# A change to a kernel

A Trainium2 kernel in Tile for eight cores. Each change is traced through the code before it is run; then its result is given, and at the end why.

## The inputs

From the reference program:

~~~python
kernel_name = 'mk_seq_postln_d1_jaxref_r8_254fb9'
_drawn_inputs = setup_float32
def setup_float32(seed: int=0):
    np.random.seed(seed)
    _w = jnp.asarray
    def _L0_attn_setup():
        import jax, jax.numpy as jnp
        import numpy as np
        NUM_HEADS = 16
        HIDDEN = 128
        HEAD = HIDDEN // NUM_HEADS
        key = jax.random.key(0)
        k1, k2 = jax.random.split(key)
        embeddings = jax.random.normal(k1, (4, 256, HIDDEN), dtype=jnp.float32)
        w_qkv = jax.random.normal(k2, (HIDDEN, 3 * HIDDEN), dtype=jnp.float32) * (1.0 / np.sqrt(HIDDEN))
        return {'embeddings': embeddings, 'w_qkv': w_qkv}
    _L0_attn_in = _L0_attn_setup()
    def _L0_ffn_setup():
        import jax, jax.numpy as jnp
        import numpy as np
        B, S, D = (2, 64, 128)
        E, K, I = (16, 8, 128)
        I_SH = 128
        ROUTE_SCALE = 2.826
        key = jax.random.key(0)
        ks = jax.random.split(key, 8)
        s = 0.02
        return {'x': jax.random.normal(ks[0], (B, S, D), dtype=jnp.float32), 'gate_w': jax.random.normal(ks[1], (E, D), dtype=jnp.float32) * s, 'expert_bias': jnp.zeros((E,), dtype=jnp.float32), 'w_gate': jax.random.normal(ks[2], (E, I, D), dtype=jnp.float32) * s, 'w_up': jax.random.normal(ks[3], (E, I, D), dtype=jnp.float32) * s, 'w_down': jax.random.normal(ks[4], (E, D, I), dtype=jnp.float32) * s, 'shared_gate_w': jax.random.normal(ks[5], (I_SH, D), dtype=jnp.float32) * s, 'shared_up_w': jax.random.normal(ks[6], (I_SH, D), dtype=jnp.float32) * s, 'shared_down_w': jax.random.normal(ks[7], (D, I_SH), dtype=jnp.float32) * s}
    _L0_ffn_in = _L0_ffn_setup()
    _d = {'L0_attn_embeddings': _L0_attn_in['embeddings'], 'L0_attn_w_qkv': _L0_attn_in['w_qkv'], 'L0_ffn_gate_w': _L0_ffn_in['gate_w'], 'L0_ffn_expert_bias': _L0_ffn_in['expert_bias'], 'L0_ffn_w_gate': _L0_ffn_in['w_gate'], 'L0_ffn_w_up': _L0_ffn_in['w_up'], 'L0_ffn_w_down': _L0_ffn_in['w_down'], 'L0_ffn_shared_gate_w': _L0_ffn_in['shared_gate_w'], 'L0_ffn_shared_up_w': _L0_ffn_in['shared_up_w'], 'L0_ffn_shared_down_w': _L0_ffn_in['shared_down_w']}
    _x0 = _d['L0_attn_embeddings']
    _d['L0_attn_embeddings'] = jax.random.normal(jax.random.fold_in(jax.random.key(0), 1), (8, 512, 128), dtype=_x0.dtype)
    del _x0
    return _d
def setup_float32(seed=0):
    import zlib
    import numpy as np
    out = dict(_drawn_inputs(seed))
    spreads = {'L0_ffn_expert_bias': (0.0, 0.8)}
    factors = {'L0_ffn_gate_w': 8.0,
     'L0_ffn_w_gate': 8.0,
     'L0_ffn_w_up': 8.0,
     'L0_ffn_w_down': 8.0,
     'L0_ffn_shared_gate_w': 8.0,
     'L0_ffn_shared_up_w': 8.0,
     'L0_ffn_shared_down_w': 8.0}
    for name, (base, spread) in spreads.items():
        noise = np.random.default_rng([zlib.crc32(name.encode()), seed]).standard_normal(out[name].shape)
        drawn = base * np.exp(spread * noise) if base else spread * noise
        out[name] = jnp.asarray(drawn.astype(out[name].dtype))
    for name, factor in factors.items():
        out[name] = (out[name] * factor).astype(out[name].dtype)
    return out
def setup_inputs():
    return {k: jnp.asarray(v).astype(jnp.bfloat16) for k, v in setup_float32(0).items()}
~~~

## The kernel

This version passes the check below.

~~~python
from contextlib import ExitStack
import numpy as np
import concourse.bass as bass
import concourse.tile as tile
from concourse import mybir
BF = mybir.dt.bfloat16
F32 = mybir.dt.float32
ALU = mybir.AluOpType
ACTF = mybir.ActivationFunctionType
D = 128
NB = 4
H = 16
HD = 8
E = 16
NT = 32
SCALE = 1.0 / float(np.sqrt(128.0))
ROUTE_SCALE = 2.826
EPS = 1e-5
LIM = 10.0
SENDS = ((0, 1), (2,), (3,))
def input_shard_spec():
    return {"L0_attn_embeddings": (("core_a", "core_b", "hbm"), None, None)}
def kernel(tc, ins, outs):
    nc = tc.nc
    x_in = ins["L0_attn_embeddings"]
    out = outs[0]
    with (
        tc.sbuf_pool(name="const", bufs=1) as cp,
        tc.sbuf_pool(name="work", bufs=2) as wp,
        tc.sbuf_pool(name="pexp", bufs=4) as pp,
        tc.psum_pool(name="psS", bufs=2) as psS,
        tc.psum_pool(name="psC", bufs=2) as psC,
        tc.psum_pool(name="psM", bufs=2) as psM,
        tc.tile_pool(name="dram", bufs=1, space=bass.MemoryType.DRAM) as dp,
        ExitStack() as order,
    ):
        order.enter_context(tc.manual_schedule())
        xT = cp.tile([128, 512], BF, name="xT")
        nc.sync.dma_start_transpose(out=xT[:], in_=x_in[0, :, :])
        wqkv = cp.tile([128, 3 * D], BF, name="wqkv")
        nc.scalar.dma_start(out=wqkv[:], in_=ins["L0_attn_w_qkv"][:, :])
        mask_np = np.zeros((128, 2 * H), np.float32)
        for p in range(128):
            mask_np[p, p // HD] = LIM
            mask_np[p, H + p // HD] = -LIM
        mask_t = nc.inline_tensor(mask_np, name="hmask")
        mask = cp.tile([128, 2 * H], F32, name="mask")
        nc.scalar.dma_start(out=mask[:], in_=mask_t[:, :])
        nc.scalar.preload_act_table_set("exp_and_others")
        x_tok = cp.tile([128, NB, D], BF, name="x_tok")
        gw = cp.tile([16, D], BF, name="gw")
        ebias16 = cp.tile([128, E], BF, name="ebias16")
        wT = {nm: cp.tile([128, E + 1, 128], BF, name="wT" + nm) for nm in "ugd"}
        for nm, key, skey in (
            ("u", "L0_ffn_w_up", "L0_ffn_shared_up_w"),
            ("g", "L0_ffn_w_gate", "L0_ffn_shared_gate_w"),
            ("d", "L0_ffn_w_down", "L0_ffn_shared_down_w"),
        ):
            nc.sync.dma_start_transpose(
                out=wT[nm][:, 0:E, :].rearrange("p e i -> p (e i)"),
                in_=ins[key][:, :, :].rearrange("e i d -> (e i) d"),
            )
            nc.sync.dma_start_transpose(out=wT[nm][:, E, :], in_=ins[skey][:, :])
            if nm == "u":
                nc.sync.dma_start(out=x_tok[:], in_=x_in[0, :, :].rearrange("(b p) d -> p b d", p=128))
                nc.sync.dma_start(out=gw[:], in_=ins["L0_ffn_gate_w"][:, :])
                nc.sync.dma_start(out=ebias16[:], in_=ins["L0_ffn_expert_bias"][:].partition_broadcast(128))
        zt = cp.tile([128, 128], BF, name="zt")
        nc.vector.memset(zt[:], 0.0)
        idf = cp.tile([128, 128], F32, name="idf")
        idb = cp.tile([128, 128], BF, name="idb")
        mhalf = cp.tile([128, 1], F32, name="mhalf")
        nc.gpsimd.memset(idf[:], 1.0)
        nc.gpsimd.affine_select(
            out=idf[:], in_=idf[:], pattern=[[-1, 128]], compare_op=ALU.is_equal,
            fill=0.0, base=0, channel_multiplier=1,
        )
        nc.vector.tensor_copy(out=idb[:], in_=idf[:])
        nc.vector.memset(mhalf[:], -0.5)
        vaug = cp.tile([128, NB, H, HD + 1], BF, name="vaug")
        nc.vector.memset(vaug[:], 1.0)
        warm = psM.tile([128, 128], F32, tag="m", name="warm")
        def warmup(n):
            for i in range(n):
                nc.tensor.matmul(warm[:], lhsT=zt[:], rhs=zt[:], start=True, stop=True)
        warmup(20)
        q_ps = psC.tile([128, 512], F32, tag="c", name="q_ps")
        nc.tensor.matmul(q_ps[:, 0:128], lhsT=wqkv[:, 0:D], rhs=xT[:, 0:128], start=True, stop=True)
        k_ps = psS.tile([128, 512], F32, tag="S", name="k_ps")
        nc.tensor.matmul(k_ps[:], lhsT=wqkv[:, D:2 * D], rhs=xT[:], start=True, stop=True)
        q2_ps = psC.tile([128, 512], F32, tag="c", name="q2_ps")
        nc.tensor.matmul(q2_ps[:, 128:512], lhsT=wqkv[:, 0:D], rhs=xT[:, 128:512], start=True, stop=True)
        v_ps = psM.tile([128, NB, D], F32, tag="m", name="v_ps")
        for b in range(NB):
            nc.tensor.matmul(v_ps[:, b, :], lhsT=xT[:, b * 128:(b + 1) * 128], rhs=wqkv[:, 2 * D:3 * D], start=True, stop=True)
        kT = cp.tile([128, 512], BF, name="kT")
        qT = cp.tile([128, 512], BF, name="qT")
        kTm = [cp.tile([128, 512], BF, name=f"kTm{h}") for h in range(H)]
        def clip(dst, src):
            nc.vector.tensor_scalar(dst, src, LIM, -LIM, ALU.min, ALU.max)
        def kmask(h, src=None, eng=None):
            (eng or nc.vector).tensor_scalar(
                kTm[h][:], (kT if src is None else src)[:], mask[:, h:h + 1], mask[:, H + h:H + h + 1], ALU.min, ALU.max
            )
        clip(qT[:, 0:128], q_ps[:, 0:128])
        kmask(0, k_ps)
        nc.scalar.activation(kT[:], k_ps[:], ACTF.Copy)
        kmask(1)
        gwT = cp.tile([128, 16], F32, name="gwT")
        ebias = cp.tile([128, E], F32, name="ebias")
        x1 = [cp.tile([128, D], F32, name=f"x1_{b}") for b in range(NB)]
        x1T = cp.tile([128, 512], BF, name="x1T")
        uc = [cp.tile([128, E, 128], BF, name=f"uc{b}") for b in range(3)]
        us = {b: cp.tile([128, E, 128], BF, name=f"us{b}") for b in range(3)}
        cb = [cp.tile([128, E, 128], BF, name=f"cb{b}") for b in range(2)]
        widths = [len(g) * D + (2 if 0 in g else 0) for g in SENDS]
        mine = [cp.tile([128, w], BF, name=f"mine{k}") for k, w in enumerate(widths)]
        every = [cp.tile([128, 8, w], BF, name=f"every{k}") for k, w in enumerate(widths)]
        amax = cp.tile([128, 2], F32, name="amax")
        ones = cp.tile([128, 1], BF, name="ones")
        nc.gpsimd.memset(ones[:], 1.0)
        cdram = dp.tile([2, E, 128], BF, name="cdram")
        S_tiles, P_tiles, ctxs = {}, {}, {}
        def emit_S(n, gap=0):
            b, t = divmod(n, 8)
            S = psS.tile([128, 2, NB, 128], F32, tag="S", name="S")
            S_tiles[n] = S
            for ii in range(2):
                for kb in range(NB):
                    nc.tensor.matmul(
                        S[:, ii, kb, :], lhsT=kTm[2 * t + ii][:, kb * 128:(kb + 1) * 128],
                        rhs=qT[:, b * 128:(b + 1) * 128], start=True, stop=True,
                    )
                if ii == 0:
                    warmup(gap)
        def emit_exp(n):
            P = pp.tile([128, 2, NB, 128], BF, tag="P", name="P")
            P_tiles[n] = P
            nc.scalar.activation(P[:], S_tiles[n][:], ACTF.Exp, scale=SCALE)
        def emit_ctx(n):
            b, t = divmod(n, 8)
            if t == 0:
                ctxs[b] = psC.tile([128, H, HD + 1], F32, tag="c", name="ctx")
            P = P_tiles.pop(n)
            for ii in range(2):
                for kb in range(NB):
                    nc.tensor.matmul(
                        ctxs[b][:, 2 * t + ii, :], lhsT=P[:, ii, kb, :], rhs=vaug[:, kb, 2 * t + ii, :],
                        start=(t == 0 and ii == 0 and kb == 0),
                        stop=(t == 7 and ii == 1 and kb == NB - 1),
                        skip_group_check=True,
                    )
        st_ = {}
        def rstd_of(mv):
            ve = wp.tile([128, 1], F32, tag="ve", name="ve")
            nc.gpsimd.tensor_scalar(ve[:], mv[:, 1:2], EPS, None, ALU.add)
            r = wp.tile([128, 1], F32, tag="r", name="rstd")
            nc.gpsimd.tensor_tensor(r[:], ve[:], mhalf[:], ALU.pow)
            return r
        def ln1_a(b):
            ctx = ctxs[b]
            rec = wp.tile([128, H], F32, tag="rec", name="rec")
            nc.vector.reciprocal(rec[:], ctx[:, :, HD])
            at = wp.tile([128, H, HD], F32, tag="at", name="at")
            nc.vector.tensor_tensor(at[:], ctx[:, :, 0:HD], rec[:].unsqueeze(2).broadcast_to([128, H, HD]), ALU.mult)
            y = wp.tile([128, D], F32, tag="y", name="y")
            nc.vector.tensor_tensor(y[:], at[:].rearrange("p h d -> p (h d)"), x_tok[:, b, :], ALU.add)
            st = wp.tile([128, 6], F32, tag="st", name="st")
            nc.vector.bn_stats(st[:], y[:])
            mv = wp.tile([128, 2], F32, tag="mv", name="mv")
            nc.vector.bn_aggr(mv[:], st[:])
            r = rstd_of(mv)
            st_[b] = dict(y=y, mv=mv, r=r)
        def ln1_b(b):
            s = st_[b]
            nc.vector.tensor_scalar(x1[b][:], s["y"][:], s["mv"][:, 0:1], s["r"][:], ALU.subtract, ALU.mult)
        def ln1_c(b):
            xp = psM.tile([128, 128], F32, tag="m", name="xp")
            nc.tensor.transpose(xp[:], x1[b][:], idf[:])
            x1Tf = wp.tile([128, 128], F32, tag="x1Tf", name="x1Tf")
            nc.vector.tensor_copy(out=x1T[:, b * 128:(b + 1) * 128], in_=xp[:])
            nc.vector.tensor_copy(out=x1Tf[:], in_=xp[:])
            st_[b]["x1Tf"] = x1Tf
        def gate_a(b):
            gp = psM.tile([128, E], F32, tag="m", name="gp")
            nc.tensor.matmul(gp[:], lhsT=st_[b]["x1Tf"][:], rhs=gwT[:], start=True, stop=True)
            st_[b]["gp"] = gp
        def gate_b(b, silu):
            gp = st_[b]["gp"]
            s = wp.tile([128, E], F32, tag="s", name="s")
            ex = wp.tile([128, E], F32, tag="ex", name="ex")
            e1 = wp.tile([128, E], F32, tag="e1", name="e1")
            if not silu:
                gm = wp.tile([128, E], F32, tag="gm", name="gm")
                nc.vector.tensor_scalar(gm[:], gp[:], -80.0, None, ALU.max)
                nc.scalar.activation(ex[:], gm[:], ACTF.Exp, scale=-1.0)
                nc.vector.tensor_scalar_add(e1[:], ex[:], 1.0)
                nc.vector.reciprocal(s[:], e1[:])
            else:
                nc.vector.tensor_scalar_add(e1[:], gp[:], 1e-12)
                nc.scalar.activation(ex[:], e1[:], ACTF.Silu)
                rg = wp.tile([128, E], F32, tag="rg", name="rg")
                nc.vector.reciprocal(rg[:], e1[:])
                nc.vector.tensor_tensor(s[:], ex[:], rg[:], ALU.mult)
            sel = wp.tile([128, E], F32, tag="sel", name="sel")
            nc.vector.tensor_tensor(sel[:], s[:], ebias[:], ALU.add)
            m8 = wp.tile([128, 8], F32, tag="m8", name="m8")
            nc.vector.max(m8[:], sel[:])
            rep = wp.tile([128, E], F32, tag="rep", name="rep")
            nc.vector.match_replace(rep[:], m8[:], sel[:], -3.0e38)
            w = wp.tile([128, E], F32, tag="w", name="w")
            sw = wp.tile([128, 1], F32, tag="sw", name="sw")
            nc.vector.scalar_tensor_tensor(w[:], rep[:], -2.9e38, s[:], ALU.is_lt, ALU.mult, accum_out=sw[:])
            rs = wp.tile([128, 1], F32, tag="rs", name="rs")
            nc.vector.reciprocal(rs[:], sw[:])
            c = wp.tile([128, E], BF, tag="c", name="c")
            nc.vector.tensor_scalar(c[:], w[:], rs[:], ROUTE_SCALE, ALU.mult, ALU.mult)
            st_[b]["c"] = c
        def gate_dma(b):
            ct = psM.tile([16, 128], BF, tag="m", name="ct")
            nc.tensor.transpose(ct[:], st_[b]["c"][:], idb[:])
            cT = wp.tile([16, 128], BF, tag="cT", name="cT")
            nc.vector.tensor_copy(out=cT[:], in_=ct[:])
            nc.sync.dma_start(out=cdram[b, :, :], in_=cT[:])
            nc.sync.dma_start(
                out=cb[b][:], in_=cdram[b, :, :].rearrange("e t -> (e t)").partition_broadcast(128)
            )
        def gate_pe(b, half):
            cbp = psM.tile([128, 8, 128], BF, tag="m", name="cbp")
            c = st_[b]["c"]
            for i in range(8):
                e = 8 * half + i
                nc.tensor.transpose(cbp[:, i, :], c[:, e:e + 1].broadcast_to([128, 128]), idb[:])
            return cbp
        def up_mm(b, e0, n, pool, tag):
            ps = pool.tile([128, n, 128], F32, tag=tag, name="u_ps")
            for i in range(n):
                nc.tensor.matmul(
                    ps[:, i, :], lhsT=wT["u"][:, e0 + i, :], rhs=x1T[:, b * 128:(b + 1) * 128], start=True, stop=True
                )
            return ps
        up_cur = {}
        def up(b, e0, n):
            if e0 % 4 == 0:
                up_cur[b] = psM.tile([128, 4, 128], F32, tag="m", name="u_ps")
            ps = up_cur[b]
            for i in range(n):
                nc.tensor.matmul(
                    ps[:, e0 % 4 + i, :], lhsT=wT["u"][:, e0 + i, :], rhs=x1T[:, b * 128:(b + 1) * 128],
                    start=True, stop=True,
                )
            if (e0 + n) % 4 == 0:
                e1 = e0 + n - 4
                nc.vector.tensor_copy(out=us[b][:, e1:e1 + 4, :], in_=ps[:])
        def ucmul(b, half, eng):
            r = slice(8 * half, 8 * half + 8)
            eng.tensor_tensor(uc[b][:, r, :], us[b][:, r, :], cb[b][:, r, :], ALU.mult)
        uss = cp.tile([128, 384], BF, name="uss")
        def up_s():
            ps = psM.tile([128, 384], F32, tag="m", name="us_ps")
            nc.tensor.matmul(ps[:], lhsT=wT["u"][:, E, :], rhs=x1T[:, 0:384], start=True, stop=True)
            nc.vector.tensor_copy(out=uss[:], in_=ps[:])
        def gwt():
            gw_ps = psM.tile([128, 16], BF, tag="m", name="gw_ps")
            nc.tensor.transpose(gw_ps[:], gw[:], idb[0:16, 0:16])
            nc.vector.tensor_copy(out=gwT[:], in_=gw_ps[:])
            nc.vector.tensor_copy(out=ebias[:], in_=ebias16[:])
        mid = {n: [] for n in range(NT)}
        post = {n: [] for n in range(NT)}
        def qk_range():
            nc.vector.tensor_reduce(amax[:, 0:1], qT[:], mybir.AxisListType.X, ALU.max, apply_absolute_value=True)
            nc.vector.tensor_reduce(amax[:, 1:2], kT[:], mybir.AxisListType.X, ALU.max, apply_absolute_value=True)
            worst = cp.tile([128, 1], F32, name="worst")
            nc.vector.tensor_tensor(worst[:], amax[:, 0:1], amax[:, 1:2], ALU.max)
            w0 = len(SENDS[0]) * D
            nc.vector.tensor_scalar(mine[0][:, w0:w0 + 2], worst[:].broadcast_to([128, 2]), LIM, None, ALU.is_lt)
        post[0].append(lambda: clip(qT[:, 128:512], q2_ps[:, 128:512]))
        post[6].append(gwt)
        post[7].append(qk_range)
        for b in range(3):
            n0 = 8 * (b + 1)
            post[n0].append(lambda b=b: ln1_a(b))
            post[n0 + 2].append(lambda b=b: ln1_b(b))
            mid[n0 + 3].append(lambda b=b: ln1_c(b))
            mid[n0 + 4].append(lambda b=b: gate_a(b))
            post[n0 + 4].append(lambda b=b: gate_b(b, False))
            if b < 2:
                mid[n0 + 8].append(lambda b=b: gate_dma(b))
        for k in range(8):
            post[12 + k].append(lambda k=k: up(0, 2 * k, 2))
            post[20 + k].append(lambda k=k: up(1, 2 * k, 2))
        for k in range(4):
            post[28 + k].insert(0, lambda k=k: up(2, 4 * k, 4))
        post[22].append(lambda: ucmul(0, 0, nc.vector))
        post[23].append(lambda: ucmul(0, 1, nc.vector))
        post[30].append(lambda: ucmul(1, 1, nc.gpsimd))
        post[30].append(lambda: ucmul(1, 0, nc.vector))
        post[31].append(up_s)
        FF = [(b, e0) for b in range(NB) for e0 in (0, 8)]
        g_t, sg_t, h_t, y_t = {}, {}, {}, {}
        def emit_g(m):
            b, e0 = FF[m]
            g = psS.tile([128, 8, 128], F32, tag="S", name="g")
            for i in range(8):
                nc.tensor.matmul(g[:, i, :], lhsT=wT["g"][:, e0 + i, :], rhs=x1T[:, b * 128:(b + 1) * 128], start=True, stop=True)
            g_t[m] = g
        def emit_silu(m):
            sg = wp.tile([128, 8, 128], BF, tag="sg8", name="sg", bufs=4)
            nc.scalar.activation(sg[:], g_t[m][:], ACTF.Silu)
            sg_t[m] = sg
        def emit_h(m, eng):
            b, e0 = FF[m]
            h = wp.tile([128, 8, 128], BF, tag="h8", name="h", bufs=4)
            eng.tensor_tensor(h[:], sg_t[m][:], uc[b][:, e0:e0 + 8, :], ALU.mult)
            h_t[m] = h
        def emit_d(m, first=False):
            b, e0 = FF[m]
            if first:
                y_t[b] = psC.tile([128, D], F32, tag="c", name="yp")
                nc.tensor.matmul(y_t[b][:], lhsT=idf[:], rhs=x1[b][:], start=True, stop=False)
            for i in range(8):
                nc.tensor.matmul(y_t[b][:], lhsT=h_t[m][:, i, :], rhs=wT["d"][:, e0 + i, :], start=False, stop=(m == 7 and i == 7))
        hs = cp.tile([128, 512], BF, name="hs")
        def emit_ds(b, stop=True):
            nc.tensor.matmul(y_t[b][:], lhsT=hs[:, b * 128:(b + 1) * 128], rhs=wT["d"][:, E, :], start=False, stop=stop)
        def gs_mm(lo, hi):
            ps = psM.tile([128, hi - lo], F32, tag="m", name="gs_ps")
            nc.tensor.matmul(ps[:], lhsT=wT["g"][:, E, :], rhs=x1T[:, lo:hi], start=True, stop=True)
            return ps
        def ln2(b):
            z = y_t[b]
            st = wp.tile([128, 6], F32, tag="st", name="st2")
            nc.vector.bn_stats(st[:], z[:])
            mv = wp.tile([128, 2], F32, tag="mv", name="mv2")
            nc.vector.bn_aggr(mv[:], st[:])
            r = rstd_of(mv)
            st_[b] = dict(mv=mv, r=r)
            if b < 3:
                nmr = wp.tile([128, 1], F32, tag="nmr", name="nmr")
                nc.gpsimd.tensor_scalar(nmr[:], mv[:, 0:1], r[:], -1.0, ALU.mult, ALU.mult)
                st_[b]["nmr"] = nmr
        def ln2_b(b):
            k = [i for i, g in enumerate(SENDS) if b in g][0]
            j = SENDS[k].index(b)
            dst = mine[k][:, j * D:(j + 1) * D]
            if b < 3:
                nc.scalar.activation(dst, y_t[b][:], ACTF.Identity, bias=st_[b]["nmr"][:], scale=st_[b]["r"][:])
            else:
                nc.vector.tensor_scalar(dst, y_t[b][:], st_[b]["mv"][:, 0:1], st_[b]["r"][:], ALU.subtract, ALU.mult)
        emit_S(0, gap=4)
        for n in range(NT):
            emit_exp(n)
            if n == 0:
                for h in (13, 14):
                    kmask(h, eng=nc.gpsimd)
                for h in range(2, 6):
                    kmask(h)
                nc.vector.tensor_copy(
                    out=vaug[:, :, :, 0:HD], in_=v_ps[:].rearrange("p b (h d) -> p b h d", h=H)
                )
                for h in range(6, H):
                    if h not in (13, 14):
                        kmask(h)
            if n + 1 < NT:
                emit_S(n + 1, gap=4 if n == 0 else 0)
            else:
                emit_g(0)
            for f in mid[n]:
                f()
            if n >= 1:
                emit_ctx(n - 1)
            for f in post[n]:
                f()
        sgs = cp.tile([128, 512], BF, name="sgs")
        def cmul2(half, p):
            r = slice(8 * half, 8 * half + 8)
            nc.vector.tensor_tensor(uc[2][:, r, :], us[2][:, r, :], p[:], ALU.mult)
        emit_ctx(NT - 1)
        ln1_a(3)
        emit_silu(0)
        emit_g(1)
        c2 = [gate_pe(2, 0), gate_pe(2, 1)]
        cmul2(0, c2[0])
        emit_silu(1)
        ln1_b(3)
        emit_g(2)
        gs = gs_mm(0, 384)
        nc.scalar.activation(sgs[:, 0:384], gs[:], ACTF.Silu)
        cmul2(1, c2[1])
        emit_h(0, nc.gpsimd)
        ln1_c(3)
        emit_g(3)
        emit_silu(2)
        gate_a(3)
        emit_h(1, nc.vector)
        gate_b(3, True)
        emit_silu(3)
        emit_h(2, nc.gpsimd)
        emit_g(4)
        emit_d(1, first=True)
        nc.vector.tensor_tensor(hs[:, 0:384], sgs[:, 0:384], uss[:], ALU.mult)
        emit_h(3, nc.vector)
        emit_silu(4)
        emit_d(0)
        emit_ds(0)
        emit_g(5)
        s3 = psM.tile([128, 2, 128], F32, tag="m", name="s3")
        nc.tensor.matmul(s3[:, 0, :], lhsT=wT["g"][:, E, :], rhs=x1T[:, 384:512], start=True, stop=True)
        nc.tensor.matmul(s3[:, 1, :], lhsT=wT["u"][:, E, :], rhs=x1T[:, 384:512], start=True, stop=True)
        emit_silu(5)
        nc.scalar.activation(sgs[:, 384:512], s3[:, 0, :], ACTF.Silu)
        emit_h(4, nc.vector)
        ln2(0)
        emit_d(3, first=True)
        emit_g(6)
        emit_d(2)
        emit_ds(1)
        emit_silu(6)
        emit_h(5, nc.vector)
        nc.vector.tensor_tensor(hs[:, 384:512], sgs[:, 384:512], s3[:, 1, :], ALU.mult)
        ln2(1)
        emit_g(7)
        emit_silu(7)
        c3 = [gate_pe(3, 0), gate_pe(3, 1)]
        u3 = [up_mm(3, 0, 8, psS, "S")]
        ln2_b(0)
        emit_d(4, first=True)
        emit_d(5)
        emit_ds(2)
        u3.append(up_mm(3, 8, 8, psS, "S"))
        ln2_b(1)
        for k in range(2):
            hp = wp.tile([128, 8, 128], BF, tag="hp", name="hp")
            nc.vector.tensor_tensor(hp[:], sg_t[6 + k][:], u3[k][:], ALU.mult)
            h = wp.tile([128, 8, 128], BF, tag="h8", name="h", bufs=4)
            nc.vector.tensor_tensor(h[:], hp[:], c3[k][:], ALU.mult)
            h_t[6 + k] = h
            emit_d(6 + k, first=(k == 0))
            if k == 0:
                emit_ds(3, stop=False)
                ln2(2)
                ln2_b(2)
        ln2(3)
        ln2_b(3)
        order.close()
        def share(dst, sems):
            with tc.collective(replica_groups=[list(range(8))], shared_outs=[e[:] for e in dst], sems=sems) as cc:
                for k in range(len(dst)):
                    inc = cc.remote_dma_broadcast_einops(
                        dst[k][:], mine[k][:], remote_sem=cc.sems[k], repeat="R p f -> S p R f"
                    )
                    cc.wait_inc(cc.sems[k], inc, acquire=[dst[k][:]])
        ov = out.rearrange("r (b p) d -> p r b d", p=128)
        def store(src):
            for k, g in enumerate(SENDS):
                for half in range(2):
                    eng = nc.sync if half == 0 else nc.scalar
                    rs = slice(4 * half, 4 * half + 4)
                    for j, b in enumerate(g):
                        eng.dma_start(out=ov[:, rs, b, :], in_=src[k][:, rs, j * D:(j + 1) * D])
        share(every, len(SENDS))
        store(every)
        fl_ps = psM.tile([1, 8], F32, tag="m", name="fl_ps")
        nc.tensor.matmul(fl_ps[:], lhsT=ones[:], rhs=every[0][:, :, widths[0] - 2], start=True, stop=True)
        fl = cp.tile([1, 1], mybir.dt.int32, name="fl")
        with nc.allow_low_precision("a count of at most 1024"):
            nc.vector.tensor_reduce(fl[:], fl_ps[:], mybir.AxisListType.X, ALU.add)
        n_safe = nc.values_load(fl[0:1, 0:1], min_val=0, max_val=1024)
        def exact_ctx(b):
            ctxs[b] = psC.tile([128, H, HD + 1], F32, tag="c", name="ctx")
            for h in range(H):
                S = psS.tile([128, 512], F32, tag="S", name="Sx")
                nc.tensor.matmul(S[:], lhsT=qT[:, b * 128:(b + 1) * 128], rhs=kTm[h][:], start=True, stop=True)
                mx = wp.tile([128, 1], F32, tag="mx", name="mx")
                nc.vector.tensor_reduce(mx[:], S[:], mybir.AxisListType.X, ALU.max)
                nm = wp.tile([128, 1], F32, tag="nm", name="nm")
                nc.vector.tensor_scalar(nm[:], mx[:], -SCALE, None, ALU.mult)
                P = pp.tile([128, 512], BF, tag="Px", name="Px")
                nc.scalar.activation(P[:], S[:], ACTF.Exp, bias=nm[:], scale=SCALE)
                pt = psM.tile([128, NB, 128], BF, tag="m", name="pt")
                for kb in range(NB):
                    nc.tensor.transpose(pt[:, kb, :], P[:, kb * 128:(kb + 1) * 128], idb[:])
                PT = pp.tile([128, NB, 128], BF, tag="PT", name="PT")
                nc.vector.tensor_copy(out=PT[:], in_=pt[:])
                for kb in range(NB):
                    nc.tensor.matmul(
                        ctxs[b][:, h, :], lhsT=PT[:, kb, :], rhs=vaug[:, kb, h, :],
                        start=(h == 0 and kb == 0), stop=(h == H - 1 and kb == NB - 1), skip_group_check=True,
                    )
        def exact_ffn(b):
            y_t[b] = psC.tile([128, D], F32, tag="c", name="yp")
            rhs = x1T[:, b * 128:(b + 1) * 128]
            nc.tensor.matmul(y_t[b][:], lhsT=idf[:], rhs=x1[b][:], start=True, stop=False)
            for e in range(E + 1):
                gu = psS.tile([128, 2, 128], F32, tag="S", name="gu")
                nc.tensor.matmul(gu[:, 0, :], lhsT=wT["g"][:, e, :], rhs=rhs, start=True, stop=True)
                nc.tensor.matmul(gu[:, 1, :], lhsT=wT["u"][:, e, :], rhs=rhs, start=True, stop=True)
                sg = wp.tile([128, 128], BF, tag="sgx", name="sgx")
                nc.scalar.activation(sg[:], gu[:, 0, :], ACTF.Silu)
                hx = wp.tile([128, 128], BF, tag="hx", name="hx")
                nc.vector.tensor_tensor(hx[:], sg[:], gu[:, 1, :], ALU.mult)
                if e < E:
                    cbx = psM.tile([128, 128], BF, tag="m", name="cbx")
                    nc.tensor.transpose(cbx[:], st_[b]["c"][:, e:e + 1].broadcast_to([128, 128]), idb[:])
                    hc = wp.tile([128, 128], BF, tag="hcx", name="hcx")
                    nc.vector.tensor_tensor(hc[:], hx[:], cbx[:], ALU.mult)
                    hx = hc
                nc.tensor.matmul(y_t[b][:], lhsT=hx[:], rhs=wT["d"][:, e, :], start=False, stop=(e == E))
        with tc.If(n_safe != 1024):
            for w0, dst in ((0, qT), (D, kT)):
                p_ps = psS.tile([128, 512], F32, tag="S", name="p_ps")
                nc.tensor.matmul(p_ps[:], lhsT=wqkv[:, w0:w0 + D], rhs=xT[:], start=True, stop=True)
                nc.vector.tensor_copy(out=dst[:], in_=p_ps[:])
            for h in range(H):
                nc.vector.tensor_scalar(kTm[h][:], kT[:], mask[:, h:h + 1], 1.0 / LIM, ALU.mult, ALU.mult)
            for b in range(NB):
                exact_ctx(b)
                ln1_a(b)
                ln1_b(b)
                ln1_c(b)
                gate_a(b)
                gate_b(b, False)
                exact_ffn(b)
                ln2(b)
                ln2_b(b)
            again = [cp.tile([128, 8, w], BF, name=f"again{k}") for k, w in enumerate(widths)]
            share(again, len(SENDS))
            store(again)
~~~

## The check

Each version is built for the chip and then run in the instruction-level simulator with its race detector on. The run must end, and the outputs must be finite and agree with the reference within bounds. A version can fail by a data race, a semaphore race, a deadlock, NaN or inf, wrong values, a read of memory that it has not written, or a refusal by the build. The simulator fills memory that was never written with NaN and refuses most reads of bytes that still belong to an earlier tile. Tile gives a tile its slot at its first write; tiles of one tag take their slots in the order in which the code first writes them, while other ready work may be reordered; a deadlock over slots is found when the kernel is built.

## Change 1, to the kernel above

~~~diff
--- before.py
+++ after.py
@@ -62,7 +62,8 @@
             )
             nc.sync.dma_start_transpose(out=wT[nm][:, E, :], in_=ins[skey][:, :])
             if nm == "u":
-                nc.sync.dma_start(out=x_tok[:], in_=x_in[0, :, :].rearrange("(b p) d -> p b d", p=128))
+                nc.sync.dma_start(out=x_tok[:, 0:2, :], in_=x_in[0, 0:256, :].rearrange("(p b) d -> p b d", b=2))
+                nc.sync.dma_start(out=x_tok[:, 2:4, :], in_=x_in[0, 256:512, :].rearrange("(b p) d -> p b d", p=128))
                 nc.sync.dma_start(out=gw[:], in_=ins["L0_ffn_gate_w"][:, :])
                 nc.sync.dma_start(out=ebias16[:], in_=ins["L0_ffn_expert_bias"][:].partition_broadcast(128))
         zt = cp.tile([128, 128], BF, name="zt")
@@ -84,12 +85,16 @@
             for i in range(n):
                 nc.tensor.matmul(warm[:], lhsT=zt[:], rhs=zt[:], start=True, stop=True)
         warmup(20)
-        q_ps = psC.tile([128, 512], F32, tag="c", name="q_ps")
-        nc.tensor.matmul(q_ps[:, 0:128], lhsT=wqkv[:, 0:D], rhs=xT[:, 0:128], start=True, stop=True)
+        xT01 = xT[:, 0:256].rearrange("p (t b) -> p b t", b=2)
+        q_ps = psC.tile([128, 128], F32, tag="c", name="q_ps")
+        nc.tensor.matmul(q_ps[:], lhsT=wqkv[:, 0:D], rhs=xT01[:, 0, :], start=True, stop=True)
         k_ps = psS.tile([128, 512], F32, tag="S", name="k_ps")
         nc.tensor.matmul(k_ps[:], lhsT=wqkv[:, D:2 * D], rhs=xT[:], start=True, stop=True)
-        q2_ps = psC.tile([128, 512], F32, tag="c", name="q2_ps")
-        nc.tensor.matmul(q2_ps[:, 128:512], lhsT=wqkv[:, 0:D], rhs=xT[:, 128:512], start=True, stop=True)
+        k2_ps = psM.tile([128, 512], F32, tag="m", name="k2_ps")
+        nc.tensor.matmul(k2_ps[:], lhsT=wqkv[:, D:2 * D], rhs=xT[:], start=True, stop=True)
+        q2_ps = psC.tile([128, 384], F32, tag="c", name="q2_ps")
+        nc.tensor.matmul(q2_ps[:, 0:128], lhsT=wqkv[:, 0:D], rhs=xT01[:, 1, :], start=True, stop=True)
+        nc.tensor.matmul(q2_ps[:, 128:384], lhsT=wqkv[:, 0:D], rhs=xT[:, 256:512], start=True, stop=True)
         v_ps = psM.tile([128, NB, D], F32, tag="m", name="v_ps")
         for b in range(NB):
             nc.tensor.matmul(v_ps[:, b, :], lhsT=xT[:, b * 128:(b + 1) * 128], rhs=wqkv[:, 2 * D:3 * D], start=True, stop=True)
@@ -102,9 +107,9 @@
             (eng or nc.vector).tensor_scalar(
                 kTm[h][:], (kT if src is None else src)[:], mask[:, h:h + 1], mask[:, H + h:H + h + 1], ALU.min, ALU.max
             )
-        clip(qT[:, 0:128], q_ps[:, 0:128])
+        clip(qT[:, 0:128], q_ps[:])
         kmask(0, k_ps)
-        nc.scalar.activation(kT[:], k_ps[:], ACTF.Copy)
+        nc.scalar.activation(kT[:], k2_ps[:], ACTF.Copy)
         kmask(1)
         gwT = cp.tile([128, 16], F32, name="gwT")
         ebias = cp.tile([128, E], F32, name="ebias")
@@ -136,7 +141,11 @@
         def emit_exp(n):
             P = pp.tile([128, 2, NB, 128], BF, tag="P", name="P")
             P_tiles[n] = P
-            nc.scalar.activation(P[:], S_tiles[n][:], ACTF.Exp, scale=SCALE)
+            if n == 0:
+                for ii in range(2):
+                    nc.scalar.activation(P[:, ii, :, :], S_tiles[n][:, ii, :, :], ACTF.Exp, scale=SCALE)
+            else:
+                nc.scalar.activation(P[:], S_tiles[n][:], ACTF.Exp, scale=SCALE)
         def emit_ctx(n):
             b, t = divmod(n, 8)
             if t == 0:
@@ -185,20 +194,28 @@
             gp = psM.tile([128, E], F32, tag="m", name="gp")
             nc.tensor.matmul(gp[:], lhsT=st_[b]["x1Tf"][:], rhs=gwT[:], start=True, stop=True)
             st_[b]["gp"] = gp
-        def gate_b(b, silu):
-            gp = st_[b]["gp"]
+        def gate_b(b, silu, part=None):
+            if part != 1:
+                gp = st_[b]["gp"]
+                ex = wp.tile([128, E], F32, tag="ex", name="ex")
+                e1 = wp.tile([128, E], F32, tag="e1", name="e1")
+                if not silu:
+                    gm = wp.tile([128, E], F32, tag="gm", name="gm")
+                    nc.vector.tensor_scalar(gm[:], gp[:], -80.0, None, ALU.max)
+                    st_[b]["gm"] = gm
+                else:
+                    nc.vector.tensor_scalar_add(e1[:], gp[:], 1e-12)
+                    nc.scalar.activation(ex[:], e1[:], ACTF.Silu)
+                st_[b]["ex"], st_[b]["e1"] = ex, e1
+                if part == 0:
+                    return
+            ex, e1 = st_[b]["ex"], st_[b]["e1"]
             s = wp.tile([128, E], F32, tag="s", name="s")
-            ex = wp.tile([128, E], F32, tag="ex", name="ex")
-            e1 = wp.tile([128, E], F32, tag="e1", name="e1")
             if not silu:
-                gm = wp.tile([128, E], F32, tag="gm", name="gm")
-                nc.vector.tensor_scalar(gm[:], gp[:], -80.0, None, ALU.max)
-                nc.scalar.activation(ex[:], gm[:], ACTF.Exp, scale=-1.0)
+                nc.scalar.activation(ex[:], st_[b]["gm"][:], ACTF.Exp, scale=-1.0)
                 nc.vector.tensor_scalar_add(e1[:], ex[:], 1.0)
                 nc.vector.reciprocal(s[:], e1[:])
             else:
-                nc.vector.tensor_scalar_add(e1[:], gp[:], 1e-12)
-                nc.scalar.activation(ex[:], e1[:], ACTF.Silu)
                 rg = wp.tile([128, E], F32, tag="rg", name="rg")
                 nc.vector.reciprocal(rg[:], e1[:])
                 nc.vector.tensor_tensor(s[:], ex[:], rg[:], ALU.mult)
@@ -274,28 +291,28 @@
             nc.vector.tensor_tensor(worst[:], amax[:, 0:1], amax[:, 1:2], ALU.max)
             w0 = len(SENDS[0]) * D
             nc.vector.tensor_scalar(mine[0][:, w0:w0 + 2], worst[:].broadcast_to([128, 2]), LIM, None, ALU.is_lt)
-        post[0].append(lambda: clip(qT[:, 128:512], q2_ps[:, 128:512]))
+        post[0].append(lambda: clip(qT[:, 128:512], q2_ps[:]))
         post[6].append(gwt)
         post[7].append(qk_range)
         for b in range(3):
-            n0 = 8 * (b + 1)
+            n0, late = 8 * (b + 1), int(b < 2)
             post[n0].append(lambda b=b: ln1_a(b))
             post[n0 + 2].append(lambda b=b: ln1_b(b))
-            mid[n0 + 3].append(lambda b=b: ln1_c(b))
-            mid[n0 + 4].append(lambda b=b: gate_a(b))
-            post[n0 + 4].append(lambda b=b: gate_b(b, False))
+            (mid[n0 + 4] if late else post[n0 + 3]).append(lambda b=b: ln1_c(b))
+            mid[n0 + 4 + late].append(lambda b=b: gate_a(b))
+            post[n0 + 4 + late].append(lambda b=b: gate_b(b, False, part=0))
+            post[n0 + 5 + late].append(lambda b=b: gate_b(b, False, part=1))
             if b < 2:
-                mid[n0 + 8].append(lambda b=b: gate_dma(b))
+                mid[n0 + 9].append(lambda b=b: gate_dma(b))
         for k in range(8):
-            post[12 + k].append(lambda k=k: up(0, 2 * k, 2))
-            post[20 + k].append(lambda k=k: up(1, 2 * k, 2))
-        for k in range(4):
-            post[28 + k].insert(0, lambda k=k: up(2, 4 * k, 4))
-        post[22].append(lambda: ucmul(0, 0, nc.vector))
-        post[23].append(lambda: ucmul(0, 1, nc.vector))
+            post[13 + k].append(lambda k=k: up(0, 2 * k, 2))
+            if k < 7:
+                post[21 + k].append(lambda k=k: up(1, 2 * k, 2 if k < 6 else 4))
+        for k, n in enumerate((28, 29, 30, 30)):
+            post[n].insert(0, lambda k=k: up(2, 4 * k, 4))
+        post[23].append(lambda: ucmul(0, 0, nc.vector))
+        post[24].append(lambda: ucmul(0, 1, nc.vector))
         post[30].append(lambda: ucmul(1, 1, nc.gpsimd))
-        post[30].append(lambda: ucmul(1, 0, nc.vector))
-        post[31].append(up_s)
         FF = [(b, e0) for b in range(NB) for e0 in (0, 8)]
         g_t, sg_t, h_t, y_t = {}, {}, {}, {}
         def emit_g(m):
@@ -351,16 +368,13 @@
         for n in range(NT):
             emit_exp(n)
             if n == 0:
-                for h in (13, 14):
-                    kmask(h, eng=nc.gpsimd)
                 for h in range(2, 6):
                     kmask(h)
                 nc.vector.tensor_copy(
                     out=vaug[:, :, :, 0:HD], in_=v_ps[:].rearrange("p b (h d) -> p b h d", h=H)
                 )
                 for h in range(6, H):
-                    if h not in (13, 14):
-                        kmask(h)
+                    kmask(h)
             if n + 1 < NT:
                 emit_S(n + 1, gap=4 if n == 0 else 0)
             else:
@@ -381,54 +395,57 @@
         emit_g(1)
         c2 = [gate_pe(2, 0), gate_pe(2, 1)]
         cmul2(0, c2[0])
+        ucmul(1, 0, nc.vector)
         emit_silu(1)
         ln1_b(3)
         emit_g(2)
-        gs = gs_mm(0, 384)
-        nc.scalar.activation(sgs[:, 0:384], gs[:], ACTF.Silu)
+        emit_silu(2)
+        emit_g(3)
+        emit_silu(3)
         cmul2(1, c2[1])
         emit_h(0, nc.gpsimd)
         ln1_c(3)
-        emit_g(3)
-        emit_silu(2)
         gate_a(3)
         emit_h(1, nc.vector)
-        gate_b(3, True)
-        emit_silu(3)
+        gs = gs_mm(0, 384)
+        e1 = gate_b(3, True, part=0)
+        nc.scalar.activation(sgs[:, 0:384], gs[:], ACTF.Silu)
+        emit_g(4)
+        emit_silu(4)
+        emit_h(3, nc.vector)
         emit_h(2, nc.gpsimd)
-        emit_g(4)
+        gate_b(3, True, part=1)
+        up_s()
         emit_d(1, first=True)
         nc.vector.tensor_tensor(hs[:, 0:384], sgs[:, 0:384], uss[:], ALU.mult)
-        emit_h(3, nc.vector)
-        emit_silu(4)
         emit_d(0)
+        emit_g(5)
+        emit_silu(5)
         emit_ds(0)
-        emit_g(5)
+        emit_h(4, nc.vector)
+        emit_d(3, first=True)
         s3 = psM.tile([128, 2, 128], F32, tag="m", name="s3")
         nc.tensor.matmul(s3[:, 0, :], lhsT=wT["g"][:, E, :], rhs=x1T[:, 384:512], start=True, stop=True)
         nc.tensor.matmul(s3[:, 1, :], lhsT=wT["u"][:, E, :], rhs=x1T[:, 384:512], start=True, stop=True)
-        emit_silu(5)
-        nc.scalar.activation(sgs[:, 384:512], s3[:, 0, :], ACTF.Silu)
-        emit_h(4, nc.vector)
         ln2(0)
-        emit_d(3, first=True)
         emit_g(6)
+        emit_silu(6)
         emit_d(2)
         emit_ds(1)
-        emit_silu(6)
+        nc.scalar.activation(sgs[:, 384:512], s3[:, 0, :], ACTF.Silu)
         emit_h(5, nc.vector)
         nc.vector.tensor_tensor(hs[:, 384:512], sgs[:, 384:512], s3[:, 1, :], ALU.mult)
         ln2(1)
         emit_g(7)
+        ln2_b(0)
         emit_silu(7)
         c3 = [gate_pe(3, 0), gate_pe(3, 1)]
         u3 = [up_mm(3, 0, 8, psS, "S")]
-        ln2_b(0)
         emit_d(4, first=True)
         emit_d(5)
         emit_ds(2)
+        ln2_b(1)
         u3.append(up_mm(3, 8, 8, psS, "S"))
-        ln2_b(1)
         for k in range(2):
             hp = wp.tile([128, 8, 128], BF, tag="hp", name="hp")
             nc.vector.tensor_tensor(hp[:], sg_t[6 + k][:], u3[k][:], ALU.mult)
@@ -450,14 +467,16 @@
                         dst[k][:], mine[k][:], remote_sem=cc.sems[k], repeat="R p f -> S p R f"
                     )
                     cc.wait_inc(cc.sems[k], inc, acquire=[dst[k][:]])
-        ov = out.rearrange("r (b p) d -> p r b d", p=128)
         def store(src):
             for k, g in enumerate(SENDS):
                 for half in range(2):
                     eng = nc.sync if half == 0 else nc.scalar
                     rs = slice(4 * half, 4 * half + 4)
-                    for j, b in enumerate(g):
-                        eng.dma_start(out=ov[:, rs, b, :], in_=src[k][:, rs, j * D:(j + 1) * D])
+                    if k == 0:
+                        dst = out[rs, 0:256, :].rearrange("r (p b) d -> p r (b d)", b=2)
+                    else:
+                        dst = out[rs, 128 * g[0]:128 * g[0] + 128, :].rearrange("r p d -> p r d")
+                    eng.dma_start(out=dst, in_=src[k][:, rs, 0:len(g) * D])
         share(every, len(SENDS))
         store(every)
         fl_ps = psM.tile([1, 8], F32, tag="m", name="fl_ps")
@@ -507,10 +526,11 @@
                     hx = hc
                 nc.tensor.matmul(y_t[b][:], lhsT=hx[:], rhs=wT["d"][:, e, :], start=False, stop=(e == E))
         with tc.If(n_safe != 1024):
-            for w0, dst in ((0, qT), (D, kT)):
-                p_ps = psS.tile([128, 512], F32, tag="S", name="p_ps")
-                nc.tensor.matmul(p_ps[:], lhsT=wqkv[:, w0:w0 + D], rhs=xT[:], start=True, stop=True)
-                nc.vector.tensor_copy(out=dst[:], in_=p_ps[:])
+            p_ps = psS.tile([128, 512], F32, tag="S", name="p_ps")
+            for b in range(2):
+                nc.tensor.matmul(p_ps[:, b * 128:(b + 1) * 128], lhsT=wqkv[:, 0:D], rhs=xT01[:, b, :], start=True, stop=True)
+            nc.tensor.matmul(p_ps[:, 256:512], lhsT=wqkv[:, 0:D], rhs=xT[:, 256:512], start=True, stop=True)
+            nc.vector.tensor_copy(out=qT[:], in_=p_ps[:])
             for h in range(H):
                 nc.vector.tensor_scalar(kTm[h][:], kT[:], mask[:, h:h + 1], 1.0 / LIM, ALU.mult, ALU.mult)
             for b in range(NB):
~~~

### Trace

1. The hunks, in order.
   - `x_tok` is loaded by two DMAs; blocks 0 and 1 take `"(p b) d -> p b d"`.
   - The Q projection uses `xT01`; `q_ps` is `[128, 128]` and `q2_ps` `[128, 384]` (tag `c`). A new `k2_ps` has tag `m`.
   - `clip` and the `kT` copy read the new tiles.
   - `emit_exp(0)` is split into two activations.
   - `gate_b` gets `part`; `ex`, `e1`, `gm` go through `st_`.
   - The `mid`/`post` slots of `ln1_c`, `gate_a`, `gate_b`, `gate_dma`, `up` and `ucmul` move.
   - `kmask(13)` and `kmask(14)` go to VectorE.
   - The tail is reordered.
   - `store` writes merged slices.
   - The `If` body rebuilds `qT` only.

2. Token order. `xT01[:, b, t]` is `xT[:, 2t+b]`, and `x_tok[p, b]` is token `2p+b`, so query row and residual agree: block 1, row 5 is token 11 in both. K and V keep natural order: `kT` comes from all of `xT`, `v_ps[:, b, :]` from natural blocks, and `P` is indexed by natural key block. Softmax sums over keys, so only the query order matters. At the end `out[rs, 0:256, :].rearrange("r (p b) d -> p r (b d)", b=2)` puts columns 0..127 at token `2p` and 128..255 at `2p+1`. `ln2_b` writes block j at `j * D`. The source slice has 256 of 258 columns, so the flag columns stay out. Blocks 2 and 3 go to rows 256 and 384. The orders match throughout.

3. Operands. The moving operand `xT01[:, 0, :]` steps 2 elements in the free dimension and starts element-aligned. `q2_ps` has 384 fp32, 1536 bytes, one bank, as has `ctx` (144 fp32). Banks: `psS` 2 x 4 KiB = 4, `psC` 2, `psM` 2, total 8.

4. Slots of tag `m` at the start. First writes now go `warm`, `k2_ps`, `v_ps`, with two slots. `warm` is written again by `warmup(gap)` in `emit_S(0, gap=4)` and `emit_S(1, gap=4)`, after `v_ps` in the code. Does `v_ps` wait for a tile that can only be released behind it on TensorE? `warm` indeed cannot be released yet. But `k2_ps` has one reader, `nc.scalar.activation(kT[:], k2_ps[:], ACTF.Copy)`, on ScalarE, and its writer precedes `v_ps` on TensorE. ScalarE has only DMA issues and the table preload ahead of it. So TensorE stalls at `v_ps`, the copy runs, `k2_ps` is released and its slot can serve `v_ps`. No cycle of dependences exists if any free slot is taken, although the copy stands later in the code than `v_ps`. A strictly rotating assignment would demand `warm`'s slot and close a cycle. The stated rule fixes the order of first writes and lets other ready work move; it does not bind `v_ps` to `warm`'s slot. This remains the main risk.

5. After that, `gw_ps` in `post[6]` needs one slot; `warm` ended in `emit_S(1)` and `v_ps` was copied to `vaug` at n = 0. Both are free.

6. Tag `m` in the loop. For b = 0: `xp` mid 12, `gp` mid 13, `gate_b` part 0 (the only reader of `gp`) post 13, then `up` opens at 13 and closes at 14, and so on to 20. `ct` at mid 17 falls between a close at 16 and an open at 17. For b = 1: `xp` at mid 20 meets one open `u_ps` (19 to 20); two tiles. `gp` comes at mid 21, `up(1, ...)` runs 21..27 with e0 = 0, 2, ..., 10 and finally 12 with n = 4; all 16 experts are covered. `ct` at mid 25 precedes the open at post 25. For b = 2: `ln1_c` in post 27 precedes `up(1, 12, 4)`; `gp` at mid 28 is live while `up(2, 0, 4)` runs at the front of post 28; two tiles. In post 30 the two inserts run e0 = 12 then 8, each opening its own tile.

7. Readers before writers in the loop. `ucmul(0, ...)` at 23 and 24 follows `us[0]` (post 20) and the `cb[0]` DMA (mid 17). `ucmul(1, 1, nc.gpsimd)` at 30 follows `us[1]` (post 27) and mid 25; it touches SBUF only. `ucmul(1, 0)` in the tail precedes `emit_h(2)`. `c` has two buffers: `c(2)` at post 29 replaces `c(0)`, last read at mid 17; `c(3)` replaces `c(1)`, last read at mid 25.

8. `gate_b`. With `part=None` both halves run, as the exact path needs. With `silu` part 0 writes `e1` and `ex`, part 1 reads both through `st_[3]`. Without it, part 0 writes only `gm`, and `ex` and `e1` are first written in part 1. `e1 = gate_b(...)` binds `None` to an unused name.

9. Tail slots. `sg8` has 4: silu 0..3, then silu 4 after `emit_h(0)`, silu 5 after `h(1)`, 6 and 7 after `h(2)`, `h(3)`. `psS`: `g2` follows silu 0, `g3` follows silu 1, `u3[0]` follows silu 6, `u3[1]` follows silu 7. `h8`: `h4` comes after `emit_d(1)` and `emit_d(0)`, which free two. `psC`: `y_t[1]` follows `ln1_a(3)`; `y_t[2]` follows `ln2_b(0)`; `y_t[3]` follows `ln2_b(1)`. Tag `m`: `c2` pair, `xp`, `gp`, `gs`, `us_ps`, `s3`, `c3` pair; each second predecessor has its reader earlier in the code. `up_s` fills `uss` before the `hs` product.

10. PSUM sharing. In `emit_exp(0)` each half of `S` is 512 fp32, one bank, so ScalarE on half 0 beside TensorE on half 1 uses different banks. `k_ps` and `k2_ps` are separate banks. The Trainium skill's PSUM page says `first_mm` clears bits over the whole bank; each `y_t` owns its bank and begins with the `idf` matmul, so no open group is cleared by another.

11. `If` body. `kT` is a plain copy of K, never clipped and not overwritten later, so dropping its rebuild leaves the same values for `kTm`. The `qT` rebuild writes columns 0..127, 128..255 and 256..511 of one bank before the copy.

12. Weighing. No index, data or accumulation fault appears. The riskiest new access is the first write of `v_ps` with `warm` still live; the ScalarE copy that is the last reader of `k2_ps` closes it, given assignment from the free slots. The forecast is a pass, with a build-time slot deadlock as the main alternative.

Verdict before the run: it passes the check (chance of passing: 69 in 100).

### Result

The version passed the check.

## Why change 1 passed

A near version deadlocked:

~~~text
concourse.bass_interp.DeadlockException: Deadlock detected!
Tile u_ps_991 (needed by I-992, InstMatmult from kernel.py::264) is waiting for a slot of tag 'm' of pool 'psM' (bufs=2); all of that tag's slots are held by gp_981, u_ps_967.
If the tiles on a line above must be live at the same time, raise bufs= for their tag or give some of them another tag.
Core 0, ins I-993, InstMatmult from kernel.py::264 deadlocked waiting for instruction I-992, InstMatmult from kernel.py::264 to start in instruction I-993
Core 0, ins I-994, InstMatmult from kernel.py::264 deadlocked waiting for instruction I-993, InstMatmult from kernel.py::264 to start in instruction I-994
[cut]
~~~

From that version to this one:

~~~diff
--- before.py
+++ after.py
@@ -203,5 +203,5 @@
                     gm = wp.tile([128, E], F32, tag="gm", name="gm")
                     nc.vector.tensor_scalar(gm[:], gp[:], -80.0, None, ALU.max)
-                    nc.scalar.activation(ex[:], gm[:], ACTF.Exp, scale=-1.0)
+                    st_[b]["gm"] = gm
                 else:
                     nc.vector.tensor_scalar_add(e1[:], gp[:], 1e-12)
@@ -213,4 +213,5 @@
             s = wp.tile([128, E], F32, tag="s", name="s")
             if not silu:
+                nc.scalar.activation(ex[:], st_[b]["gm"][:], ACTF.Exp, scale=-1.0)
                 nc.vector.tensor_scalar_add(e1[:], ex[:], 1.0)
                 nc.vector.reciprocal(s[:], e1[:])
@@ -300,10 +301,12 @@
             (mid[n0 + 4] if late else post[n0 + 3]).append(lambda b=b: ln1_c(b))
             mid[n0 + 4 + late].append(lambda b=b: gate_a(b))
-            post[n0 + 5 + late].append(lambda b=b: gate_b(b, False))
+            post[n0 + 4 + late].append(lambda b=b: gate_b(b, False, part=0))
+            post[n0 + 5 + late].append(lambda b=b: gate_b(b, False, part=1))
             if b < 2:
                 mid[n0 + 9].append(lambda b=b: gate_dma(b))
         for k in range(8):
             post[13 + k].append(lambda k=k: up(0, 2 * k, 2))
-            post[21 + k].append(lambda k=k: up(1, 2 * k, 2))
+            if k < 7:
+                post[21 + k].append(lambda k=k: up(1, 2 * k, 2 if k < 6 else 4))
         for k, n in enumerate((28, 29, 30, 30)):
             post[n].insert(0, lambda k=k: up(2, 4 * k, 4))
~~~

The tightest place is `psM` tag `m` (two slots) at n = 27 and 28. At 27 `up(1, 12, ...)` opens a `u_ps`; mid 28 writes `gp` of block 2; post 28 starts with `up(2, 0, 4)`, put in front by `insert(0, ...)`.

In the near version `up(1, 12, 2)` leaves its tile open at 27, and `up(1, 14, 2)` would fill and copy it only behind `up(2, 0, 4)` in post 28. `gp` is read only by `gate_b` in post 29. The third tile finds both slots taken. The message names exactly this: `u_ps_991` waits, with `gp_981` and `u_ps_967` holding. By the order of the printed code these are `up(2, 0, 4)`, `gp` of block 2 and the open `up(1, 12, 2)` tile.

Here `2 if k < 6 else 4` fills that tile and copies it to `us[1]` at 27, so `gp` and the new `u_ps` are the only two. `gate_b(b, False, part=0)` also reads `gp` already in post 28. That alone (not run) would likely still deadlock, because it stands behind `up(2, 0, 4)`; the closed tile is the deciding line.

The rule, a tile waits until a slot of its tag is released, comes from the message and the check's text.

On a chip. No chip run of this version is shown, and a pass in the simulator leaves that open.

The trace in hindsight. The forecast was right. Step 6 decided it: it counted the tag `m` tiles at 27 and 28, with `up(1, ...)` ending "finally 12 with n = 4" and `gp` beside only `up(2, 0, 4)`. 

Step 12 called the first write of `v_ps` the riskiest access; the near run shows the tag `m` count at 28 was the place that broke. Step 4's "A strictly rotating assignment would demand `warm`'s slot" was a guess about the builder. The pass settles that `v_ps` gets a slot while `warm` is live.

To carry over. When a change moves the writers and readers of tiles that share a two-slot tag, list the tiles open at each trip in emission order, `insert(0, ...)` included, and check that at least one of any two is filled and read before a third is first written, by work that does not stand behind that third tile.
